# A change to a kernel

A Trainium2 kernel in raw Bass. Each change is traced through the code before it is run; then its result is given, and at the end why.

## The inputs

From the reference program:

~~~python
kernel_name = 'mk_conv_preact_d2_conv_nhwc384_r4_37ca4e'
~~~

The reference program's inputs, by name, type and shape:

~~~text
x: float32 [32, 56, 56, 96]
L0_conv_qkv_w: float32 [288, 96]
L0_conv_qkv_b: float32 [288]
L0_conv_proj_w: float32 [96, 96]
L0_conv_proj_b: float32 [96]
L0_conv_rel_table: float32 [169, 12]
~~~

## The kernel

This version passes the check below. Parts that the changes do not touch are left out, as marked.

~~~python
from contextlib import ExitStack
import numpy as np
import concourse.bass as bass
from concourse import mybir
F32 = mybir.dt.float32
BF16 = mybir.dt.bfloat16
ALU = mybir.AluOpType
ACT = mybir.ActivationFunctionType
AX = mybir.AxisListType
IMAGES, SIDE, C = 32, 56, 96
WIN, SHIFT, HEADS = 7, 3, 12
L = WIN * WIN
D = C // HEADS
UNITS = SIDE // WIN
PAIRS = SIDE // WIN // 2
STEPS = UNITS * PAIRS
TOK = UNITS * L
HQ = 4
HG = HEADS // HQ
HP = HEADS // 2
HALF = HEADS // 2 * L
SC = HEADS * L
VC = 2 * (D + 1)
GRP = 3
EPS = 1e-5
TINY = 1e-36
ROWS2 = 2 * SIDE
TILES = 4
PW = SIDE + 4
GROUPS = SIDE // (2 * TILES)
GTOK = TILES * ROWS2
ALL_UNITS = IMAGES * UNITS
ALL_STEPS = IMAGES * STEPS
ALL_GROUPS = IMAGES * GROUPS
LOADS = UNITS
LOAD_AT, FILL_AT, STATS_AT, HIGH_AT, LOW_AT = -78, -50, -49, -27, -27
QK_AT, V_AT, O_AT, TURN_O_AT, PROJ_AT, X1_AT, X1_STATS_AT = -15, 0, 6, 7, 8, 9, 11
STAGE_AT = -10
QK_AHEAD, X_AHEAD = (1 - QK_AT) // 4, (2 - FILL_AT) // 4
Y_AT, PAIR_AT, FOUR_AT, BOX_AT = 45, 46, 47, 48
SQ_AT, DEEP_AT, WIDE_AT, RATIO_AT, OUT_AT, STORE_AT = 49, 50, 51, 52, 53, 54
NORM1 = dict(aggr=-21, mean=-20, dev=-20, var=-19, root=-19, scale=-18, weights=-16, high=-16, fold=-15)
NORM2 = dict(aggr=39, mean=40, dev=40, var=41, root=41, scale=42)
FIRST_SLOT, END_SLOT = LOAD_AT, STEPS * (IMAGES - 1) + 4 * GROUPS + STORE_AT
K_ID, K_ROLL, K_BAND, K_GRP = 0, 128, 240, 336
K_MASK = 432
K_HALF = K_MASK + 4 * L
K_WIDE = K_HALF + 2
QN = 64 + L
K_PICK = K_WIDE + ROWS2
K_N = K_PICK + QN
def shape_constants():
    k = np.zeros((128, K_N), np.float32)
    k[:, K_ID:K_ID + 128] = np.eye(128)
    for j in range(2 * SIDE):
        k[j // SIDE * SIDE + (j % SIDE + SHIFT) % SIDE, K_ROLL + j] = 1
    for c in range(C):
        k[max(0, c - 10):min(C, c + 10), K_BAND + c] = 1
# ... lines 59 to 68 left out
    for last_row in range(2):
        for last_col in range(2):
            for w in range(2):
# ... lines 72 to 74 left out
                if last_col and w == 1:
                    cut |= region[1][:, None] != region[1][None, :]
                at = K_MASK + (2 * last_row + last_col) * L
                k[64 * w:64 * w + L, at:at + L] = np.where(cut, -100.0, 0.0)
    for h in range(2):
        k[64 * h:64 * h + L, K_HALF + h] = 1
    return k
def units(s, at):
    k = s - at
    return [k // 4] if k % 4 == 0 and 0 <= k // 4 < ALL_UNITS else []
def images(s, at):
    k = s - at
    return [k // STEPS] if k % STEPS == 0 and 0 <= k // STEPS < IMAGES else []
def group_of(k):
    m, v = divmod(k - DEEP_AT // 4, UNITS)
    return GROUPS * m + v if 0 <= m < IMAGES and v < GROUPS else None
def groups(s, at):
    k = s - at
    if k % 4:
        return []
    g = group_of(k // 4 + DEEP_AT // 4)
    return [] if g is None else [g]
def steps(j):
    return [j] if 0 <= j < ALL_STEPS else []
def build(nc, x, wT, bias_row, pT, pb_row, flipped, consts, out):
    ctx = ExitStack()
    with ctx:
        def sb(name, shape, dt=F32):
            return ctx.enter_context(nc.sbuf_tensor(name, shape, dt))
        def psum(name, shape):
            return ctx.enter_context(nc.psum_tensor(name, shape, F32))
        def signal(name):
            return ctx.enter_context(nc.semaphore(name))
        K = sb("K", [128, K_N])
        ident = K[:, K_ID:K_ID + 128]
        roll = K[:, K_ROLL:K_ROLL + 2 * SIDE]
        band = K[0:C, K_BAND:K_BAND + C]
        group = K[0:C, K_GRP:K_GRP + C]
        half_of = K[:, K_HALF:K_HALF + 2]
        pick = K[0:QN, K_PICK:K_PICK + QN]
        wide_count = K[0:ROWS2, K_WIDE:K_WIDE + ROWS2]
        WT = sb("WT", [C + 1, 3 * C])
        DG = sb("DG", [C + 1, C + 1])
        WH = sb("WH", [C + 1, 2 * C], BF16)
        WL = sb("WL", [C + 1, 2 * C], BF16)
        WHV = [sb(f"WHV{i}", [C + 1, C], BF16) for i in range(2)]
        WLV = [sb(f"WLV{i}", [C + 1, C], BF16) for i in range(2)]
        PT = sb("PT", [C + 1, C])
        table = [sb(f"table{i}", [128, SC]) for i in range(4)]
        tok_in = [sb(f"tok_in{i}", [2 * SIDE, 4, C]) for i in range(LOADS)]
        X = [sb(f"X{i}", [C, UNITS * TOK]) for i in range(2)]
        XH = sb("XH", [C + 1, UNITS * TOK + 16], BF16)
        XL = sb("XL", [C + 1, UNITS * TOK + 16], BF16)
        qn = [[sb(f"qn{p}{i}", [C, 2 * TOK], BF16) for i in range(2)] for p in "hl"]
        kn = [[sb(f"kn{p}{i}", [C, 2 * TOK], BF16) for i in range(2)] for p in "hl"]
        QS = [sb(f"QS{i}", [128, HG, 2 * TOK + 16], BF16) for i in range(2)]
        KS = sb("KS", [128, HG, 2 * TOK], BF16)
        KE = [sb(f"KE{i}", [128, HEADS, 2 * TOK], BF16) for i in range(2)]
        V = [sb(f"V{i}", [128, UNITS, HP, 2, D + 1]) for i in range(2)]
        T = [sb(f"T{i}", [128, HEADS, 64]) for i in range(4)]
        MX = [sb(f"MX{i}", [128, HEADS]) for i in range(4)]
        P32 = [sb(f"P32{i}", [128, HEADS, L]) for i in range(3)]
        bias_raw = P32[0][:, :, :].rearrange("p h k -> p (h k)").rearrange("p (k h) -> p k h", h=HEADS)
        rden = sb("rden", [128, PAIRS * HEADS])
        O = [sb(f"O{i}", [128, PAIRS, C]) for i in range(2)]
        OT = sb("OT", [C + 1, TOK])
        X1 = [sb(f"X1{i}", [C, SIDE * SIDE + 8]) for i in range(2)]
        Y = sb("Y", [C, 2 * TILES, PW])
# ... lines 143 to 146 left out
        SQ = sb("SQ", [C, GTOK])
# ... lines 148 to 160 left out
        pO = psum("pO", [128, 512])
        bankA, bankB, bankC = (psum(f"pM{i}", [128, 512]) for i in range(3))
        consts_in = signal("consts_in")
        bias_in = signal("bias_in")
        pool_fills = signal("pool_fills")
        dve_fills = signal("dve_fills")
        ones_ended = signal("ones_ended")
# ... lines 168 to 177 left out
        q_made = signal("q_made")
        k_made = signal("k_made")
# ... lines 180 to 197 left out
        x1_made = signal("x1_made")
        x1_stats = signal("x1_stats")
# ... lines 200 to 203 left out
        PE_LINKS, ACT_LINKS = (3, 2), (14, 11)
        folded = signal("folded")
# ... lines 206 to 220 left out
        def win_order(ap):
            return ap.rearrange("c (w i j) -> c i w j", w=UNITS, i=WIN)
        def image_rows(first, h2, tiles):
            rows = [(first + h2 + 2 * t + SHIFT) % SIDE for t in range(tiles)]
            cut = [t for t in range(1, tiles) if rows[t] < rows[t - 1]]
            edges = [0] + cut + [tiles]
            return [(a, b - a, rows[a]) for a, b in zip(edges[:-1], edges[1:])]
        def unit_runs(u):
            return [(h2, run) for h2 in range(2) for run in image_rows(WIN * u, h2, 4 - h2)]
        def store_runs(v):
            return [(h2, run) for h2 in range(2) for run in image_rows(2 * TILES * v, h2, TILES)]
        def loads_before(U):
            return 16 * sum(len(unit_runs(u % UNITS)) for u in range(U % LOADS, U + 1, LOADS))
        def stores_before(G):
            return 16 + 16 * sum(len(store_runs(k % GROUPS)) for k in range(G % 2, G, 2))
# ... lines 236 to 238 left out
        def _(sp):
            def load(U):
                m, u = divmod(U, UNITS)
                if U >= LOADS:
                    sp.wait_ge(xT_made, U - LOADS + 1)
                for h2, (t, n, row) in unit_runs(u):
                    src = x[m][row:row + 2 * n - 1:2, :, :].rearrange("t w c -> w t c")
                    sp.dma_start(tok_in[U % LOADS][SIDE * h2:SIDE * h2 + SIDE, t:t + n, :], src
                                 ).then_inc(loaded[U % LOADS], 16)
            def stage(S):
                b = S % 2
                sp.wait_ge(kl_made, 2 * S + 2)
                if S:
                    sp.wait_ge(staged, 16 * (3 * HG + HQ) * S)
                for r, part in enumerate((0, 0, 1)):
                    for gq in range(HG):
                        sp.dma_start(KS[r:128:4, gq, :], kn[part][b][32 * gq:32 * gq + 32, :]
                                     ).then_inc(k_stacked, 16)
                sp.wait_ge(ql_made, 2 * S + 2)
                if S >= 2:
                    sp.wait_ge(scores_made, 2 * PAIRS * (S - 1))
                for r, part in enumerate((0, 1, 0)):
                    for gq in range(HG):
                        sp.dma_start(QS[b][r:128:4, gq, 0:2 * TOK], qn[part][b][32 * gq:32 * gq + 32, :]
                                     ).then_inc(staged, 16)
                sp.wait_ge(k_stacked, 16 * 3 * HG * (S + 1))
                for i in range(HQ):
                    rows = slice(32 * i, 32 * i + 32)
                    sp.dma_start(KE[b][rows, i::HQ, :], KS[rows, :, :]).then_inc(staged, 16)
            def store(G):
                m, v = divmod(G, GROUPS)
                sp.wait_ge(out_made, G + 1)
                for h2, (t, n, row) in store_runs(v):
                    dst = out[m][row:row + 2 * n - 1:2, :, :].rearrange("t w c -> w t c")
                    sp.dma_start(dst, tok_out[G % 2][SIDE * h2:SIDE * h2 + SIDE, t:t + n, :]
                                 ).then_inc(stored[G % 2], 16)
            sp.dma_start(K[:, :], consts).then_inc(consts_in, 16)
            for U in range(UNITS):
                load(U)
            sp.dma_start(WT[0:C, :], wT).then_inc(consts_in, 16)
            sp.dma_start(WT[C:C + 1, :], bias_row).then_inc(consts_in, 16)
            sp.dma_start(PT[0:C, :], pT).then_inc(consts_in, 16)
            sp.dma_start(PT[C:C + 1, :], pb_row).then_inc(consts_in, 16)
            for i in range(2):
                sp.dma_start(tok_out[i][0:1, 0, :], pb_row).then_inc(stored[i], 16)
            sp.wait_ge(pool_fills, 1)
            for q in range(L):
                i, j = q // WIN, q % WIN
                src = flipped[WIN - 1 - i:2 * WIN - 1 - i, WIN - 1 - j:2 * WIN - 1 - j, :]
                sp.dma_start(bias_raw[q:q + 65:64, :, :].rearrange("p (i j) h -> p i (j h)", i=WIN),
                             src.rearrange("(o i) j h -> o i (j h)", o=1).broadcast_to([2, WIN, WIN * HEADS])
                             ).then_inc(bias_in, 16)
            sp.wait_ge(dve_fills, len(scores_operands))
            for s in range(FIRST_SLOT, END_SLOT + 1):
                for U in units(s, LOAD_AT):
                    if U >= UNITS:
                        load(U)
                for U in units(s, STAGE_AT - 4):
                    if U % 2:
                        stage(U // 2)
                for G in groups(s, STORE_AT):
                    store(G)
            for i in range(2):
                sp.wait_ge(stored[i], stores_before(ALL_GROUPS + (ALL_GROUPS - i) % 2))
        @block.tensor
        def _(pe):
            def turn_x(U):
                pe.wait_ge(loaded[U % LOADS], loads_before(U))
                k = U - X_AHEAD
                if k >= 0:
                    pe.wait_ge(v_kept, 2 * (k + 1))
                elif U:
                    pe.wait_ge(x_kept, U)
                for t in range(4):
                    n = 2 * SIDE if t < 3 else SIDE
                    mm = pe.transpose(bankA[0:C, 2 * SIDE * t:2 * SIDE * t + n], tok_in[U % LOADS][0:n, t, :],
                                      roll[0:n, 0:n])
                mm.then_inc(xT_made, 1)
            def project(dst, col, u, done):
                xs = slice(TOK * u, TOK * u + TOK)
                pe.matmul(dst[0:C, 0:TOK], WH[:, col:col + C], XH[:, xs], start=True, stop=False)
                pe.matmul(dst[0:C, 0:TOK], WH[:, col:col + C], XL[:, xs], start=False, stop=False)
                pe.matmul(dst[0:C, 0:TOK], WL[:, col:col + C], XH[:, xs], start=False, stop=True
                          ).then_inc(done, 1)
            def qk(U):
                m, u = divmod(U, UNITS)
                if u == 0:
                    pe.wait_ge(folded, 2 * m + 1)
                pe.wait_ge(xl_made, U + 1)
                if U >= QK_AHEAD + 2:
                    pe.wait_ge(x1_made, U - QK_AHEAD - 1)
                elif U:
                    pe.wait_ge(ql_made, U)
                project(bankB, 0, u, q_made)
                G = group_of(U - QK_AHEAD - 1)
                if G is not None:
                    pe.wait_ge(out_made, G + 1)
                elif U:
                    pe.wait_ge(kl_made, U)
                project(bankC, C, u, k_made)
            def values(U):
                m, u = divmod(U, UNITS)
                if u == 0:
                    pe.wait_ge(folded, 2 * m + 2)
                pe.wait_ge(xl_made, min(U + 2, ALL_UNITS) if u < UNITS - 1 else U + 1)
                if U >= 2:
                    pe.wait_ge(o_kept, U - 1)
                else:
                    pe.wait_ge(x_kept, U + X_AHEAD)
                for w in range(2):
                    for p in range(PAIRS):
                        at = TOK * u + L * (2 * p + w)
                        xh, xl = XH[:, at:at + 64], XL[:, at:at + 64]
                        col = (2 * p + w) * C // 2
                        for part, (lhs, rhs) in enumerate(((xh, WHV), (xh, WLV), (xl, WHV))):
                            for h in range(2):
                                wv = rhs[m % 2][:, :].rearrange("c (a h d) -> c a h d", h=2, d=D)
                                mm = pe.matmul(bankA[64 * h:64 * h + 64, col:col + C // 2], lhs, wv[:, :, h, :],
                                               start=(part == 0), stop=(part == 2))
                mm.then_inc(v_made, 1)
            def scores(j):
                U, p = divmod(j, PAIRS)
                u = U % UNITS
                if j % (2 * PAIRS) == 0:
                    pe.wait_ge(staged, 16 * (3 * HG + HQ) * (U // 2 + 1))
                if j:
                    pe.wait_ge(biased, j)
                Q, E = QS[u // 2 % 2], KE[u // 2 % 2]
                for w in range(2):
                    at = TOK * (u % 2) + L * (2 * p + w)
                    for gq, h0, h1 in ((0, 0, 4), (1, 4, 6), (1, 6, 8), (2, 8, 12)):
                        bank, col = divmod(h0 * L, HALF)
                        mm = pe.matmul(pS[64 * w:64 * w + 64, bank, col:col + (h1 - h0) * L],
                                       Q[:, gq, at:at + 64], E[:, h0:h1, at:at + L], start=True, stop=True)
                mm.then_inc(scores_made, 1)
            def turn_scores(j):
                pe.wait_ge(shifted, j + 1)
                if j:
                    pe.wait_ge(p_made, j)
                for h in range(HP):
                    c, at = divmod(h, HP // 2)
                    mm = pe.transpose(pP[:, c, QN * at:QN * at + QN], T[j % 4][0:QN, 2 * h:2 * h + 2, :], pick)
                mm.then_inc(turned, 1)
            def times_v(j):
                U, p = divmod(j, PAIRS)
# ... lines 384 to 388 left out
                for h in range(HP):
                    col = VC * (HP * p + h)
                    for w in range(2):
                        mm = pe.matmul(pO[64 * w:64 * w + L, col:col + VC], P32[j % 3][:, 2 * h + w, :],
                                       V[U % 2][:, 2 * p + w, h, :, :], start=True, stop=True)
                mm.then_inc(pv_made, 1)
            def turn_o(U):
                pe.wait_ge(o_made, U + 1)
                if U + 1 + X_AHEAD < ALL_UNITS:
                    pe.wait_ge(x_kept, U + 2 + X_AHEAD)
                elif U + 1 < ALL_UNITS:
                    pe.wait_ge(v_kept, 2 * (U + 2))
                else:
                    pe.wait_ge(o_kept, U)
                for p in range(PAIRS):
                    mm = pe.transpose(bankA[0:C, QN * p:QN * p + QN], O[U % 2][0:QN, p, :], pick)
                mm.then_inc(oT_made, 1)
            def project_o(U):
                pe.wait_ge(o_kept, U + 1)
                G = group_of(U + 1)
                if G is not None:
                    pe.wait_ge(ratio_made, G + 1)
                elif U + 1 + QK_AHEAD < ALL_UNITS:
                    pe.wait_ge(ql_made, U + 2 + QK_AHEAD)
                pe.matmul(bankB[0:C, 0:TOK], PT[:, :], OT[:, :], start=True, stop=True).then_inc(proj_made, 1)
            def norm_mean(m, which):
                pe.wait_ge(norm_aggr[which], m + 1)
                wait_for_values(m, which, "mean")
                pe.matmul(bankA[0:C, 0:1], group, mv[which][:, 0:1], start=True, stop=True
                          ).then_inc(norm_pe[which], 1)
            def norm_variance(m, which):
                pe.wait_ge(norm_act[which], ACT_LINKS[which] * m + 3)
                pe.matmul(bankA[0:C, 0:1], group, g[which][:, V2:V2 + 1], start=True, stop=True
                          ).then_inc(norm_pe[which], 1)
            def norm_weights(m):
                pe.wait_ge(norm_act[0], ACT_LINKS[0] * m + 12)
                wait_for_values(m, 0, "weights")
                pe.matmul(bankA[0:C + 1, 0:3 * C], DG[:, :], WT[:, :], start=True, stop=True
                          ).then_inc(norm_pe[0], 1)
            def wait_for_values(m, which, link):
                for U in units(STEPS * m + (NORM1, NORM2)[which][link], V_AT):
                    pe.wait_ge(v_kept, 2 * U + 2)
            def wait_for_statistics(s):
                for m in images(s - 1, NORM1["var"]):
                    pe.wait_ge(norm_act[0], ACT_LINKS[0] * m + 5)
                for m in images(s - 1, NORM2["var"]):
                    pe.wait_ge(norm_act[1], ACT_LINKS[1] * m + 5)
                for m in images(s - 2, NORM1["weights"]):
                    pe.wait_ge(folded, 2 * m + 2)
            def deep_squares(G):
                k = STEPS * (G // GROUPS) // 4 + G % GROUPS + DEEP_AT // 4
# ... lines 440 to 446 left out
                for t in range(TILES):
                    mm = pe.matmul(bankB[0:ROWS2, C * t:C * t + C], SQ[:, ROWS2 * t:ROWS2 * t + ROWS2], band,
                                   start=True, stop=True)
                mm.then_inc(csq_made, 1)
            def wide_squares(G):
                pe.wait_ge(csq_kept, G + 1)
                pe.matmul(bankB[0:ROWS2, 0:TILES * C], wide_count, csq[:, :], start=True, stop=True
                          ).then_inc(den_made, 1)
            def deep_y(G):
                k = STEPS * (G // GROUPS) // 4 + G % GROUPS + DEEP_AT // 4
                pe.wait_ge(ybox2_made, G + 1)
                if k + QK_AHEAD < ALL_UNITS:
                    pe.wait_ge(kl_made, k + QK_AHEAD + 1)
                else:
                    pe.wait_ge(out_made, G)
                for t in range(TILES):
                    mm = pe.matmul(bankC[0:ROWS2, C * t:C * t + C], ybox2[:, ROWS2 * t:ROWS2 * t + ROWS2], band,
                                   start=True, stop=True)
                mm.then_inc(num_made, 1)
            def turn_x1(G):
                m, v = divmod(G, GROUPS)
                pe.wait_ge(numt_made, G + 1)
                for t in range(TILES):
                    at = ROWS2 * (TILES * v + t)
                    mm = pe.transpose(bankC[0:ROWS2, C * t:C * t + C], X1[m % 2][0:C, at:at + ROWS2],
                                      ident[0:C, 0:C])
                mm.then_inc(x1T_made, 1)
            pe.wait_ge(consts_in, 16 * 5)
            pe.wait_ge(dve_fills, len(scores_operands) + 1)
# ... lines 476 to 508 left out
        def _(act):
            act.preload_act_table_set("natural_log_exp_and_others")
            def keep_x(U):
                m, u = divmod(U, UNITS)
                act.wait_ge(xT_made, U + 1)
                if U >= 2 * UNITS:
                    act.wait_ge(x1_made, U - 2 * UNITS + 1)
                src = bankA[0:C, 0:TOK].rearrange("c (i w j) -> c i w j", i=WIN, w=UNITS)
                act.activation(win_order(X[m % 2][:, TOK * u:TOK * u + TOK]), src, ACT.Copy).then_inc(x_kept, 1)
            def high_qk(U):
                b, s = U // 2 % 2, slice(TOK * (U % 2), TOK * (U % 2) + TOK)
                act.wait_ge(q_made, U + 1)
                if U >= 4:
                    act.wait_ge(staged, 16 * (3 * HG + HQ) * (U // 2 - 1))
                act.activation(qn[0][b][:, s], bankB[0:C, 0:TOK], ACT.Copy).then_inc(qh_made, 1)
                act.wait_ge(k_made, U + 1)
                act.activation(kn[0][b][:, s], bankC[0:C, 0:TOK], ACT.Copy).then_inc(kh_made, 1)
            def keep_v(U):
                act.wait_ge(v_made, U + 1)
                if U >= 2:
                    act.wait_ge(pv_made, PAIRS * (U - 1))
                for h in range(2):
                    ps = slice(64 * h, 64 * h + L)
                    act.activation(V[U % 2][ps, :, :, h, 0:D],
                                   bankA[ps, 0:PAIRS * C].rearrange("p (w a d) -> p w a d", w=UNITS, d=D), ACT.Copy
                                   ).then_inc(v_kept, 1)
            def exponentials(j):
                act.wait_ge(turned, j + 1)
                if j >= 3:
                    act.wait_ge(pv_made, j - 2)
                src = pP[:, :, 0:3 * QN].rearrange("p c (a q) -> p c a q", q=QN)[:, :, :, 0:2 * L]
                act.activation(P32[j % 3][:, :, :].rearrange("p (c a w) q -> p c a (w q)", c=2, w=2), src, ACT.Exp
                               ).then_inc(p_made, 1)
            def keep_o(U):
                act.wait_ge(oT_made, U + 1)
                if U:
                    act.wait_ge(proj_made, U)
                src = bankA[0:C, 0:PAIRS * QN].rearrange("c (a q) -> c a q", q=QN)[:, :, 0:2 * L]
                act.activation(OT[0:C, :].rearrange("c (a q) -> c a q", q=2 * L), src, ACT.Copy
                               ).then_inc(o_kept, 1)
            def norm_link(m, which, k, ins):
                ins.then_inc(norm_act[which], 1)
                act.wait_ge(norm_act[which], ACT_LINKS[which] * m + k)
            def norm_deviation(m, which):
                gw = g[which]
                act.wait_ge(norm_pe[which], PE_LINKS[which] * m + 1)
                norm_link(m, which, 1, act.activation(gw[:, MINUS_MEAN:MINUS_MEAN + 1], bankA[0:C, 0:1], ACT.Copy,
                                                      scale=-1.0))
                norm_link(m, which, 2, act.activation(gw[:, DEV:DEV + 1], bankA[0:C, 0:1], ACT.Identity,
                                                      scale=-1.0, bias=mv[which][:, 0:1]))
                norm_link(m, which, 3, act.activation(gw[:, V2:V2 + 1], gw[:, DEV:DEV + 1], ACT.Identity,
                                                      scale=gw[:, DEV:DEV + 1], bias=mv[which][:, 1:2]))
            def norm_root(m, which):
                gw = g[which]
                act.wait_ge(norm_pe[which], PE_LINKS[which] * m + 2)
                norm_link(m, which, 4, act.activation(gw[:, VE:VE + 1], bankA[0:C, 0:1], ACT.Identity,
                                                      bias=epsilon[:, 0:1]))
                norm_link(m, which, 5, act.activation(gw[:, LN:LN + 1], bankA[0:C, 0:1], ACT.Ln,
                                                      bias=epsilon[:, 0:1]))
            def norm_scale(m, which):
                gw = g[which]
                def col(i):
                    return gw[:, i:i + 1]
                norm_link(m, which, 6, act.activation(col(R0), col(LN), ACT.Exp, scale=-0.5))
                norm_link(m, which, 7, act.activation(col(SQR), col(R0), ACT.Square))
                norm_link(m, which, 8, act.activation(col(SQV), col(SQR), ACT.Identity, scale=col(VE)))
                norm_link(m, which, 9, act.activation(col(NW), col(SQV), ACT.Identity, scale=-0.5,
                                                      bias=one_half[:, 0:1]))
                if which and m:
                    act.wait_ge(sq_made, GROUPS * m)
                norm_link(m, which, 10, act.activation(col(RS), col(R0), ACT.Identity, scale=col(NW)))
                if which:
                    norm_link(m, 1, 11, act.activation(col(NB), col(MINUS_MEAN), ACT.Identity, scale=col(RS)))
                else:
                    norm_link(m, 0, 11, act.activation(DG[0:C, C:C + 1], col(MINUS_MEAN), ACT.Identity,
                                                       scale=col(RS)))
                    norm_link(m, 0, 12, act.activation(DG[0:C, 0:C], ident[0:C, 0:C], ACT.Identity, scale=col(RS)))
            def high_weights(m):
                act.wait_ge(norm_pe[0], PE_LINKS[0] * m + 3)
                if m:
                    act.wait_ge(k_made, UNITS * m)
                norm_link(m, 0, 13, act.activation(WH[:, :], bankA[0:C + 1, 0:2 * C], ACT.Copy))
                if m >= 2:
                    act.wait_ge(v_made, UNITS * (m - 1))
                norm_link(m, 0, 14, act.activation(WHV[m % 2][:, :], bankA[0:C + 1, 2 * C:3 * C], ACT.Copy))
            def normalise(G):
                m, v = divmod(G, GROUPS)
                x1 = X1[m % 2][:, GTOK * v:GTOK * v + GTOK].rearrange("c (r w) -> c r w", w=SIDE)
                if v == 0:
                    act.wait_ge(wrapped, (UNITS + 1) * (m + 1))
                if G:
                    act.wait_ge(ybox_step, 3 * G)
                act.activation(Y[:, :, 2:2 + SIDE], x1, ACT.Identity,
                               bias=g[1][:, NB:NB + 1], scale=g[1][:, RS:RS + 1]).then_inc(y_made, 1)
            def square(G):
                m, v = divmod(G, GROUPS)
                if G:
                    act.wait_ge(csq_made, G)
                act.activation(SQ[:, :], X1[m % 2][:, GTOK * v:GTOK * v + GTOK], ACT.Square,
                               bias=g[1][:, NB:NB + 1], scale=g[1][:, RS:RS + 1]).then_inc(sq_made, 1)
            def square_box(G):
                act.wait_ge(ybox_step, 3 * G + 3)
                if G:
                    act.wait_ge(num_made, G)
                act.activation(ybox2[:, :], ybox[:, :], ACT.Square).then_inc(ybox2_made, 1)
            def keep_squares(G):
                act.wait_ge(csq_made, G + 1)
                if G:
                    act.wait_ge(den_made, G)
                act.activation(csq[:, :], bankB[0:ROWS2, 0:TILES * C], ACT.Copy).then_inc(csq_kept, 1)
            def invert(G):
                act.wait_ge(den_made, G + 1)
                if G:
                    act.wait_ge(numt_made, G)
                act.activation(rd[:, :], bankB[0:ROWS2, 0:TILES * C], ACT.Ln, bias=tiny[0:ROWS2, 0:1]
                               ).then_inc(ln_made, 1)
                act.wait_ge(ln_made, G + 1)
                act.activation(rd[:, :], rd[:, :], ACT.Exp, scale=-1.0).then_inc(rd_made, 1)
            act.wait_ge(ones_ended, 1)
            act.wait_ge(dve_setup, 3)
            for s in range(FIRST_SLOT, END_SLOT + 1):
                for U in units(s, V_AT):
                    keep_v(U)
                for G in groups(s, SQ_AT):
                    square(G)
                for G in groups(s, Y_AT):
                    normalise(G)
                for U in units(s, FILL_AT):
                    keep_x(U)
                for U in units(s, TURN_O_AT):
# ... lines 639 to 659 left out
        def _(dve):
            def add_bias(j):
                U, p = divmod(j, PAIRS)
                dve.wait_ge(scores_made, j + 1)
                if j >= 4:
                    dve.wait_ge(turned, j - 3)
                tab = table[2 * (U % UNITS == UNITS - 1) + (p == PAIRS - 1)]
                dve.tensor_tensor(T[j % 4][:, :, 0:L].rearrange("p (b h) k -> p b h k", b=2),
                                  pS[:, :, 0:HALF].rearrange("p b (h k) -> p b h k", k=L),
                                  tab[:, :].rearrange("p (b h k) -> p b h k", b=2, k=L), ALU.add
                                  ).then_inc(biased, 1)
            def maximum(j):
                dve.wait_ge(biased, j + 1)
                dve.tensor_reduce(MX[j % 4][:, :], T[j % 4][:, :, 0:L],
                                  AX.X, ALU.max).then_inc(maxed, 1)
            def low_q(U):
                b, s = U // 2 % 2, slice(TOK * (U % 2), TOK * (U % 2) + TOK)
                dve.wait_ge(qh_made, U + 1)
                dve.tensor_tensor(qn[1][b][:, s], bankB[0:C, 0:TOK], qn[0][b][:, s], ALU.subtract
                                  ).then_inc(ql_made, 1)
            def low_k(U):
                b, s = U // 2 % 2, slice(TOK * (U % 2), TOK * (U % 2) + TOK)
                dve.wait_ge(kh_made, U + 1)
                dve.tensor_tensor(kn[1][b][:, s], bankC[0:C, 0:TOK], kn[0][b][:, s], ALU.subtract
                                  ).then_inc(kl_made, 1)
            got = pO[:, 0:PAIRS * HP * VC].rearrange("p (a d) -> p a d", d=D + 1)
            def invert_sums(U):
                dve.wait_ge(pv_made, PAIRS * U + PAIRS)
                if U:
                    dve.wait_ge(o_made, U)
                dve.reciprocal(rden[:, :], got[:, :, D]).then_inc(rden_made, 1)
            def divide_o(U):
                dve.wait_ge(rden_made, U + 1)
                if U >= 2:
                    dve.wait_ge(oT_made, U - 1)
                dve.tensor_tensor(O[U % 2][:, :, :].rearrange("p a (h d) -> p (a h) d", d=D), got[:, :, 0:D],
                                  rden[:, :].unsqueeze(2).broadcast_to([128, PAIRS * HEADS, D]), ALU.mult
                                  ).then_inc(o_made, 1)
            def add_residual(U):
                m, u = divmod(U, UNITS)
                dve.wait_ge(proj_made, U + 1)
                if m >= 2:
                    dve.wait_ge(x1T_made, GROUPS * (m - 2) + min(u, GROUPS - 1) + 1)
                dst = X1[m % 2][0:C, TOK * u + SHIFT:TOK * u + SHIFT + TOK].rearrange("c (i w j) -> c i w j", i=WIN, j=WIN)
                src = bankB[0:C, 0:TOK].rearrange("c (w i j) -> c i w j", w=UNITS, i=WIN)
                dve.tensor_tensor(dst, src, win_order(X[m % 2][:, TOK * u:TOK * u + TOK]), ALU.add
                                  ).then_inc(x1_made, 1)
            def stats_of_x1(U):
                m, u = divmod(U, UNITS)
                dve.wait_ge(x1_made, U + 1)
                dve.bn_stats(stats[1][:, u, :], X1[m % 2][0:C, TOK * u + SHIFT:TOK * u + SHIFT + TOK]
                             ).then_inc(x1_stats, 1)
            def stats_of_x(U):
                m, u = divmod(U, UNITS)
                dve.wait_ge(x_kept, U + 1)
                dve.bn_stats(stats[0][:, u, :], X[m % 2][:, TOK * u:TOK * u + TOK]).then_inc(x_stats, 1)
            def norm_mean(m, which):
                dve.wait_ge((x_stats, x1_stats)[which], UNITS * (m + 1))
                if m:
                    dve.wait_ge(norm_act[which], ACT_LINKS[which] * m)
                dve.bn_aggr(mv[which][:, :], stats[which][:, :, :].rearrange("c u s -> c (u s)")
                            ).then_inc(norm_aggr[which], 1)
            def fold(m):
                dve.wait_ge(norm_act[0], ACT_LINKS[0] * m + 14)
                dve.tensor_tensor(WL[:, :], bankA[0:C + 1, 0:2 * C], WH[:, :], ALU.subtract).then_inc(folded, 1)
                dve.tensor_tensor(WLV[m % 2][:, :], bankA[0:C + 1, 2 * C:3 * C], WHV[m % 2][:, :], ALU.subtract
                                  ).then_inc(folded, 1)
            def scale_squares(G):
                dve.wait_ge(rd_made, G + 1)
                dve.scalar_tensor_tensor(out=bankB[0:ROWS2, 0:TILES * C], in0=bankB[0:ROWS2, 0:TILES * C], scalar=TINY,
                                         in1=rd[:, :], op0=ALU.add, op1=ALU.mult).then_inc(dent_made, 1)
            def scale_boxes(G):
                dve.wait_ge(num_made, G + 1)
                if G:
                    dve.wait_ge(out_made, G)
                dve.scalar_tensor_tensor(out=numt[:, :], in0=bankC[0:ROWS2, 0:TILES * C], scalar=TINY,
                                         in1=rd[:, :], op0=ALU.add, op1=ALU.mult).then_inc(numt_made, 1)
            def ratio(G):
                dve.wait_ge(dent_made, G + 1)
                dve.wait_ge(numt_made, G + 1)
                dve.scalar_tensor_tensor(out=numt[:, :], in0=bankB[0:ROWS2, 0:TILES * C], scalar=-2.0, in1=numt[:, :],
                                         op0=ALU.add, op1=ALU.mult).then_inc(ratio_made, 1)
            def result(G):
                dve.wait_ge(x1T_made, G + 1)
                dve.wait_ge(ratio_made, G + 1)
                dve.wait_ge(stored[G % 2], stores_before(G))
                dve.tensor_tensor(tok_out[G % 2][:, :, :].rearrange("p t c -> p (t c)"),
                                  bankC[0:ROWS2, 0:TILES * C], numt[:, :], ALU.subtract).then_inc(out_made, 1)
            def setup_link(k, ins):
                ins.then_inc(dve_setup, 1)
                dve.wait_ge(dve_setup, k)
            def make_tables():
                dve.wait_ge(bias_in, 16 * L)
                setup_link(8, dve.tensor_copy(table[0][:, :].rearrange("p (h k) -> p h k", h=HEADS),
                                              bias_raw[:, :, :].rearrange("p k h -> p h k")))
                for i, t in enumerate((3, 2, 1, 0)):
                    mask = K[:, K_MASK + L * t:K_MASK + L * t + L].unsqueeze(1).broadcast_to([128, HEADS, L])
                    setup_link(9 + i, dve.tensor_tensor(
                        table[t][:, :].rearrange("p (h k) -> p h k", h=HEADS),
                        table[0][:, :].rearrange("p (h k) -> p h k", h=HEADS), mask, ALU.add))
# ... lines 760 to 765 left out
            dve.memset(epsilon[:, :], EPS).then_inc(dve_setup, 1)
            dve.memset(one_half[:, :], 1.5).then_inc(dve_setup, 1)
            setup_link(4, dve.tensor_scalar(WT[:, 0:C], WT[:, 0:C], float(D) ** -0.5, None, ALU.mult))
            for b in range(2):
                setup_link(5 + b, dve.tensor_copy(
                    V[b][:, :, :, :, D].rearrange("p w a h -> p (w a) h"),
                    half_of.unsqueeze(1).broadcast_to([128, UNITS * HP, 2])))
            setup_link(7, dve.tensor_copy(DG[C:C + 1, :], K[C:C + 1, K_ID:K_ID + C + 1]))
            for s in range(FIRST_SLOT, END_SLOT + 1):
                if s == -2:
                    make_tables()
                for m in images(s, NORM1["fold"]):
                    fold(m)
                for j in steps(s + 1):
                    add_bias(j)
                for U in units(s, X1_AT):
                    add_residual(U)
                for U in units(s, QK_AT + 1):
                    low_k(U)
                for U in units(s, STATS_AT):
                    stats_of_x(U)
                for j in steps(s + 1):
                    maximum(j)
                for G in groups(s, RATIO_AT):
                    scale_squares(G)
                    scale_boxes(G)
                    ratio(G)
                for G in groups(s, OUT_AT):
                    result(G)
                for U in units(s, QK_AT):
                    low_q(U)
                for U in units(s, O_AT):
                    invert_sums(U)
                    divide_o(U)
                for U in units(s, X1_AT):
                    if U % UNITS == UNITS - 1:
                        stats_of_x1(U)
                for U in units(s, X1_STATS_AT):
                    if U % UNITS < UNITS - 1:
                        stats_of_x1(U)
                for m in images(s, NORM1["aggr"]):
                    norm_mean(m, 0)
                for m in images(s, NORM2["aggr"]):
                    norm_mean(m, 1)
        @block.gpsimd
        def _(pool):
            def high_x(U):
                m, u = divmod(U, UNITS)
                s = slice(TOK * u, TOK * u + TOK)
                pool.wait_ge(x_kept, U + 1)
                if m:
                    pool.wait_ge(v_made, U - UNITS + 1)
                pool.tensor_copy(XH[0:C, s], X[m % 2][:, s]).then_inc(xh_made, 1)
            def low_x(U):
                m, u = divmod(U, UNITS)
                s = slice(TOK * u, TOK * u + TOK)
                pool.wait_ge(xh_made, U + 1)
                pool.tensor_tensor(XL[0:C, s], X[m % 2][:, s], XH[0:C, s], ALU.subtract).then_inc(xl_made, 1)
            def pairs_of_y(G):
                pool.wait_ge(y_made, G + 1)
                pool.tensor_tensor(y2[:, :, 0:SIDE + 3], Y[:, :, 0:SIDE + 3], Y[:, :, 1:SIDE + 4], ALU.add
                                   ).then_inc(ybox_step, 1)
            def fours_of_y(G):
                pool.wait_ge(ybox_step, 3 * G + 1)
                pool.tensor_tensor(y4[:, :, :], y2[:, :, 0:SIDE], y2[:, :, 2:SIDE + 2], ALU.add
                                   ).then_inc(ybox_step, 1)
            def box(G):
                pool.wait_ge(ybox_step, 3 * G + 2)
                if G:
                    pool.wait_ge(ybox2_made, G)
                pool.tensor_tensor(ybox[:, :].rearrange("c (r w) -> c r w", w=SIDE), y4[:, :, :],
                                   Y[:, :, 4:SIDE + 4], ALU.add).then_inc(ybox_step, 1)
            def wrap(U):
# ... lines 839 to 842 left out
                if U:
                    pool.wait_ge(wrapped, (UNITS + 1) * m + u)
                n = WIN if u < UNITS - 1 else WIN - 1
                pool.tensor_copy(of_row[:, WIN * u:WIN * u + n, 0:SHIFT], after[:, WIN * u:WIN * u + n, 0:SHIFT]
                                 ).then_inc(wrapped, 1)
                if n < WIN:
                    end = SIDE * SIDE
                    pool.wait_ge(wrapped, (UNITS + 1) * m + UNITS)
                    pool.tensor_copy(X1[m % 2][0:C, end - SIDE:end - SIDE + SHIFT], X1[m % 2][0:C, end:end + SHIFT]
                                     ).then_inc(wrapped, 1)
            def shift(j):
                pool.wait_ge(maxed, j + 1)
                t = T[j % 4][:, :, 0:L]
                pool.tensor_tensor(t, t, MX[j % 4][:, :].unsqueeze(2).broadcast_to([128, HEADS, L]),
                                   ALU.subtract).then_inc(shifted, 1)
            zero = [P32[0], XL, V[0], V[1], T[0], T[1], T[2], T[3], O[0], O[1], Y]
            one = [XH, OT]
            for t in zero:
                pool.memset(t[tuple([slice(None)] * len(t.shape))], 0.0).then_inc(pool_fills, 1)
            for t in one:
                pool.memset(t[tuple([slice(None)] * len(t.shape))], 1.0).then_inc(pool_fills, 1)
            pool.wait_ge(pool_fills, len(zero) + len(one))
            pool.memset(XH[0:C, UNITS * TOK:], 0.0).then_inc(ones_ended, 1)
            for s in range(FIRST_SLOT, END_SLOT + 1):
                for G in groups(s, BOX_AT):
                    box(G)
                for j in steps(s + 1):
                    shift(j)
                for G in groups(s, PAIR_AT):
                    pairs_of_y(G)
                for G in groups(s, FOUR_AT):
                    fours_of_y(G)
                for U in units(s, HIGH_AT):
                    high_x(U)
                for U in units(s, LOW_AT):
                    low_x(U)
                for U in units(s, X1_STATS_AT + 1):
# ... lines 880 to 884 left out
def kernel(x, L0_conv_qkv_w, L0_conv_qkv_b, L0_conv_proj_w, L0_conv_proj_b, L0_conv_rel_table):
# ... lines 886 to 896 left out
    }
    nc = bacc.Bacc("TRN2", target_bir_lowering=False, num_devices=1)
    args = [nc.dram_tensor(k, a.shape, mybir.dt.from_np(a.dtype), kind="ExternalInput").ap()
            for k, a in arrays.items()]
    out = nc.dram_tensor("out", (IMAGES, SIDE, SIDE, C), F32, kind="ExternalOutput").ap()
# ... lines 902 to 905 left out
~~~

## The check

Each version is built for the chip and then run in the instruction-level simulator with its race detector on. The run must end, and the outputs must be finite and agree with the reference within bounds. A version can fail by a data race, a semaphore race, a deadlock, NaN or inf, wrong values, a read of memory that it has not written, or a refusal by the build. The simulator fills memory that was never written with NaN and refuses most reads of bytes that still belong to an earlier tile.

## Change 1, to the kernel above

~~~diff
--- before.py
+++ after.py
@@ -33,14 +33,14 @@
 ALL_STEPS = IMAGES * STEPS
 ALL_GROUPS = IMAGES * GROUPS
 LOADS = UNITS
-LOAD_AT, FILL_AT, STATS_AT, HIGH_AT, LOW_AT = -78, -50, -49, -27, -27
+LOAD_AT, FILL_AT, STATS_AT, HIGH_AT, LOW_AT = -82, -54, -53, -27, -27
 QK_AT, V_AT, O_AT, TURN_O_AT, PROJ_AT, X1_AT, X1_STATS_AT = -15, 0, 6, 7, 8, 9, 11
 STAGE_AT = -10
 QK_AHEAD, X_AHEAD = (1 - QK_AT) // 4, (2 - FILL_AT) // 4
-Y_AT, PAIR_AT, FOUR_AT, BOX_AT = 45, 46, 47, 48
-SQ_AT, DEEP_AT, WIDE_AT, RATIO_AT, OUT_AT, STORE_AT = 49, 50, 51, 52, 53, 54
-NORM1 = dict(aggr=-21, mean=-20, dev=-20, var=-19, root=-19, scale=-18, weights=-16, high=-16, fold=-15)
-NORM2 = dict(aggr=39, mean=40, dev=40, var=41, root=41, scale=42)
+Y_AT, PAIR_AT, FOUR_AT, BOX_AT = 49, 50, 51, 52
+SQ_AT, DEEP_AT, WIDE_AT, RATIO_AT, OUT_AT, STORE_AT = 53, 54, 55, 56, 57, 58
+NORM1 = dict(aggr=-25, mean=-24, dev=-24, var=-23, root=-23, scale=-22, weights=-20, high=-20, fold=-19)
+NORM2 = dict(aggr=43, mean=44, dev=44, var=45, root=45, scale=46)
 FIRST_SLOT, END_SLOT = LOAD_AT, STEPS * (IMAGES - 1) + 4 * GROUPS + STORE_AT
 K_ID, K_ROLL, K_BAND, K_GRP = 0, 128, 240, 336
 K_MASK = 432
@@ -115,8 +115,8 @@
         wide_count = K[0:ROWS2, K_WIDE:K_WIDE + ROWS2]
         WT = sb("WT", [C + 1, 3 * C])
         DG = sb("DG", [C + 1, C + 1])
-        WH = sb("WH", [C + 1, 2 * C], BF16)
-        WL = sb("WL", [C + 1, 2 * C], BF16)
+        WH = [sb(f"WH{i}", [C + 1, 2 * C], BF16) for i in range(2)]
+        WL = [sb(f"WL{i}", [C + 1, 2 * C], BF16) for i in range(2)]
         WHV = [sb(f"WHV{i}", [C + 1, C], BF16) for i in range(2)]
         WLV = [sb(f"WLV{i}", [C + 1, C], BF16) for i in range(2)]
         PT = sb("PT", [C + 1, C])
@@ -273,6 +273,7 @@
                     sp.dma_start(dst, tok_out[G % 2][SIDE * h2:SIDE * h2 + SIDE, t:t + n, :]
                                  ).then_inc(stored[G % 2], 16)
             sp.dma_start(K[:, :], consts).then_inc(consts_in, 16)
+            sp.wait_ge(pool_fills, LOADS)
             for U in range(UNITS):
                 load(U)
             sp.dma_start(WT[0:C, :], wT).then_inc(consts_in, 16)
@@ -281,7 +282,7 @@
             sp.dma_start(PT[C:C + 1, :], pb_row).then_inc(consts_in, 16)
             for i in range(2):
                 sp.dma_start(tok_out[i][0:1, 0, :], pb_row).then_inc(stored[i], 16)
-            sp.wait_ge(pool_fills, 1)
+            sp.wait_ge(pool_fills, LOADS + 1)
             for q in range(L):
                 i, j = q // WIN, q % WIN
                 src = flipped[WIN - 1 - i:2 * WIN - 1 - i, WIN - 1 - j:2 * WIN - 1 - j, :]
@@ -310,15 +311,14 @@
                 elif U:
                     pe.wait_ge(x_kept, U)
                 for t in range(4):
-                    n = 2 * SIDE if t < 3 else SIDE
-                    mm = pe.transpose(bankA[0:C, 2 * SIDE * t:2 * SIDE * t + n], tok_in[U % LOADS][0:n, t, :],
-                                      roll[0:n, 0:n])
+                    at = 2 * SIDE * t
+                    mm = pe.transpose(bankA[0:C, at:at + 2 * SIDE], tok_in[U % LOADS][:, t, :], roll[0:2 * SIDE, :])
                 mm.then_inc(xT_made, 1)
-            def project(dst, col, u, done):
+            def project(dst, col, m, u, done):
                 xs = slice(TOK * u, TOK * u + TOK)
-                pe.matmul(dst[0:C, 0:TOK], WH[:, col:col + C], XH[:, xs], start=True, stop=False)
-                pe.matmul(dst[0:C, 0:TOK], WH[:, col:col + C], XL[:, xs], start=False, stop=False)
-                pe.matmul(dst[0:C, 0:TOK], WL[:, col:col + C], XH[:, xs], start=False, stop=True
+                pe.matmul(dst[0:C, 0:TOK], WH[m % 2][:, col:col + C], XH[:, xs], start=True, stop=False)
+                pe.matmul(dst[0:C, 0:TOK], WH[m % 2][:, col:col + C], XL[:, xs], start=False, stop=False)
+                pe.matmul(dst[0:C, 0:TOK], WL[m % 2][:, col:col + C], XH[:, xs], start=False, stop=True
                           ).then_inc(done, 1)
             def qk(U):
                 m, u = divmod(U, UNITS)
@@ -329,13 +329,13 @@
                     pe.wait_ge(x1_made, U - QK_AHEAD - 1)
                 elif U:
                     pe.wait_ge(ql_made, U)
-                project(bankB, 0, u, q_made)
+                project(bankB, 0, m, u, q_made)
                 G = group_of(U - QK_AHEAD - 1)
                 if G is not None:
                     pe.wait_ge(out_made, G + 1)
                 elif U:
                     pe.wait_ge(kl_made, U)
-                project(bankC, C, u, k_made)
+                project(bankC, C, m, u, k_made)
             def values(U):
                 m, u = divmod(U, UNITS)
                 if u == 0:
@@ -348,12 +348,12 @@
                 for w in range(2):
                     for p in range(PAIRS):
                         at = TOK * u + L * (2 * p + w)
-                        xh, xl = XH[:, at:at + 64], XL[:, at:at + 64]
+                        xh, xl = XH[:, at:at + L], XL[:, at:at + L]
                         col = (2 * p + w) * C // 2
                         for part, (lhs, rhs) in enumerate(((xh, WHV), (xh, WLV), (xl, WHV))):
                             for h in range(2):
                                 wv = rhs[m % 2][:, :].rearrange("c (a h d) -> c a h d", h=2, d=D)
-                                mm = pe.matmul(bankA[64 * h:64 * h + 64, col:col + C // 2], lhs, wv[:, :, h, :],
+                                mm = pe.matmul(bankA[64 * h:64 * h + L, col:col + C // 2], lhs, wv[:, :, h, :],
                                                start=(part == 0), stop=(part == 2))
                 mm.then_inc(v_made, 1)
             def scores(j):
@@ -585,9 +585,9 @@
                     norm_link(m, 0, 12, act.activation(DG[0:C, 0:C], ident[0:C, 0:C], ACT.Identity, scale=col(RS)))
             def high_weights(m):
                 act.wait_ge(norm_pe[0], PE_LINKS[0] * m + 3)
-                if m:
-                    act.wait_ge(k_made, UNITS * m)
-                norm_link(m, 0, 13, act.activation(WH[:, :], bankA[0:C + 1, 0:2 * C], ACT.Copy))
+                if m >= 2:
+                    act.wait_ge(k_made, UNITS * (m - 1))
+                norm_link(m, 0, 13, act.activation(WH[m % 2][:, :], bankA[0:C + 1, 0:2 * C], ACT.Copy))
                 if m >= 2:
                     act.wait_ge(v_made, UNITS * (m - 1))
                 norm_link(m, 0, 14, act.activation(WHV[m % 2][:, :], bankA[0:C + 1, 2 * C:3 * C], ACT.Copy))
@@ -721,7 +721,7 @@
                             ).then_inc(norm_aggr[which], 1)
             def fold(m):
                 dve.wait_ge(norm_act[0], ACT_LINKS[0] * m + 14)
-                dve.tensor_tensor(WL[:, :], bankA[0:C + 1, 0:2 * C], WH[:, :], ALU.subtract).then_inc(folded, 1)
+                dve.tensor_tensor(WL[m % 2][:, :], bankA[0:C + 1, 0:2 * C], WH[m % 2][:, :], ALU.subtract).then_inc(folded, 1)
                 dve.tensor_tensor(WLV[m % 2][:, :], bankA[0:C + 1, 2 * C:3 * C], WHV[m % 2][:, :], ALU.subtract
                                   ).then_inc(folded, 1)
             def scale_squares(G):
@@ -778,20 +778,20 @@
                     fold(m)
                 for j in steps(s + 1):
                     add_bias(j)
+                for G in groups(s, RATIO_AT):
+                    scale_squares(G)
+                    scale_boxes(G)
+                    ratio(G)
                 for U in units(s, X1_AT):
                     add_residual(U)
+                for G in groups(s, OUT_AT):
+                    result(G)
                 for U in units(s, QK_AT + 1):
                     low_k(U)
                 for U in units(s, STATS_AT):
                     stats_of_x(U)
                 for j in steps(s + 1):
                     maximum(j)
-                for G in groups(s, RATIO_AT):
-                    scale_squares(G)
-                    scale_boxes(G)
-                    ratio(G)
-                for G in groups(s, OUT_AT):
-                    result(G)
                 for U in units(s, QK_AT):
                     low_q(U)
                 for U in units(s, O_AT):
@@ -855,7 +855,7 @@
                 t = T[j % 4][:, :, 0:L]
                 pool.tensor_tensor(t, t, MX[j % 4][:, :].unsqueeze(2).broadcast_to([128, HEADS, L]),
                                    ALU.subtract).then_inc(shifted, 1)
-            zero = [P32[0], XL, V[0], V[1], T[0], T[1], T[2], T[3], O[0], O[1], Y]
+            zero = [*tok_in, P32[0], XL, V[0], V[1], T[0], T[1], T[2], T[3], O[0], O[1], Y]
             one = [XH, OT]
             for t in zero:
                 pool.memset(t[tuple([slice(None)] * len(t.shape))], 0.0).then_inc(pool_fills, 1)
~~~

### Trace

1. Hunks in diff order.
   - Slots: LOAD/FILL/STATS go 4 earlier. Y through STORE and all of NORM2 go 4 later, and all of NORM1 goes 4 earlier. X_AHEAD and DEEP_AT // 4 follow.
   - WH and WL become pairs (SBUF, bf16).
   - SP: the first loads wait `pool_fills` at LOADS, the bias loads at LOADS + 1.
   - turn_x: the fourth transpose takes 112 rows (bankA columns 336:448).
   - project and its two callers in qk take `m` and use WH/WL[m % 2].
   - values: 49 stationary columns and 49 output rows in bankA.
   - high_weights: WH[m % 2], with a looser `k_made` wait.
   - fold: WL[m % 2].
   - DVE loop: the ratio block and result move up.
   - Pool: tok_in is zero-filled first.

2. Constants. UNITS = 8, PAIRS = 4, STEPS = 32, GROUPS = 7, TOK = 392. X_AHEAD = (2 + 54) // 4 = 14 (was 13), QK_AHEAD stays 4, DEEP_AT // 4 = 13 (was 12).

3. Does the fill rotation of bankA still line up? turn_x(14) has k = 0 and waits `v_kept` 2. keep_v(0) is slot 0 and keep_x(14) is slot 56 - 54 = 2. turn_o(U) waits `x_kept` U + 16, that is unit U + 15, at slot 4U + 6, before slot 4U + 7. values(1) waits `x_kept` 15, unit 14, slot 2, before slot 4. The chain fill, turn_o, values keeps its phase.

4. X reuse. keep_x(16) is slot 10 and waits `x1_made` 1. add_residual(0) is slot 9, an earlier slot on DVE. It reads X[0] at unit 0 and its increment is on that read. This also holds for the middle unit 100: slot 346 against add_residual(84) at slot 345.

5. tok_in. Eight memsets come first in `zero`, each raising `pool_fills`. SP waits for 8 before any load, so the zeros precede the DMA data. P32[0] is the ninth fill, which matches `LOADS + 1` for the bias_raw loads. The h2 = 1 loads write only t = 0..2, so rows 56:112 of t = 3 stay zero through later reloads. The transpose reads 112 rows, all written, against roll[0:112, 0:112]. Column 448 is below 512 fp32, so the bank holds it.

6. values. The outputs are partitions 0:49 and 64:113. keep_v reads `slice(64 * h, 64 * h + L)`, exactly those. `start=(part == 0)` on each half clears bits only in the quadrants that half writes. Earlier columns are complete by then, because all three parts of a column block finish before the next block.

7. WH pair. high_weights(2) writes WH[0] after `k_made >= 8`, so every qk of image 0 has completed both projections. For WL, fold waits `norm_act[0]` 14m + 14, which follows that wait on ACT. The added space is 2 × 384 = 768 bytes per partition. The printed tensors total about 191,000 bytes before the growth, and the left-out ones appear to be near 15,000 judging by their uses. That stays below roughly 208 KiB, though some declarations are left out.

8. DVE order. The ratio block lies in slots ≡ 0 mod 4. project_o(U) waits ratio of group_of(U + 1). For U = 12 that is G = 0 at slot 56, and project_o(12) serves add_residual(12) at slot 57. DVE reaches ratio first, so there is no cycle. result(0) at slot 57 waits `x1T_made`, which turn_x1 gives after `numt_made` from slot 56. No circular wait appears in the printed lines.

9. Statistics slots against each other, modulo 32.
   - Old NORM1: mean 12, var 13, scale 14, weights 16, fold 17. Old NORM2: mean 8, var 9, scale 10.
   - New NORM1: aggr 7, mean 8, var 9, scale 10, weights and high 12, fold 13. New NORM2: aggr 11, mean 12, var 13, scale 14.
   - So NORM1 weights now shares slot 12 with NORM2 mean. With real numbers, NORM1 for m = 2 has weights at 64 - 20 = 44 and fold at 45. NORM2 for m = 0 has mean and dev at 44 and var at 45.

10. Both use bankA. `pe.matmul(bankA[0:C + 1, 0:3 * C], DG[:, :], WT[:, :], ...)` writes columns 0:288. `pe.matmul(bankA[0:C, 0:1], group, mv[which][:, 0:1], ...)` writes column 0, inside that range. Does a wait separate them?
    - norm_weights(2) waits `norm_act[0]` 14·2 + 12 = 40 and, through wait_for_values, `v_kept` 24 for unit 11.
    - norm_mean(0, 1) waits `norm_aggr[1]` 1, raised by DVE in slot 43, and the same `v_kept` 24. Neither names `folded` nor the reader of the other result.

11. Could the left-out PE loop order save it? Its text is untouched, so both possible orders are tried.
    - Weights first: the mean matmul may write bankA column 0 before high_weights reads `bankA[0:C + 1, 0:2 * C]` on ACT. It may also come before fold's read in slot 45 on DVE. DVE raises `norm_aggr[1]` before it reaches fold, so that wait cannot imply fold. Column 0 belongs to the q weights, so a clobber would also damage WH or WL.
    - Mean first: the weights matmul rewrites column 0 while norm_deviation(0, 1) reads `bankA[0:C, 0:1]` twice on ACT. Nothing in norm_weights waits `norm_act[1]`.

12. Does wait_for_statistics close it? `images(s - 2, NORM1["weights"])` gives `folded` 2m + 2 only at slot 46 for m = 2. `images(s - 1, NORM2["var"])` also acts at slot 46. Neither acts at slot 44. Before the change no other bankA statistics matmul fell between weights (48) and its fold (49), so a wait two slots later sufficed. Now norm_variance(0, 1) at slot 45 is a second writer. Its `norm_act[1]` 3 wait orders it after three ACT deviation links, not after DVE's fold.

13. Are these conflicts in hardware terms too? The Trainium skill's PSUM page says that two engines on one bank × quadrant at once collide whatever the columns, and that a semaphore has to guard the bank. Partitions 0:96 are common to all these accesses.

14. Remaining places. norm_scale(m, 1) at 32m + 46 waits `sq_made` 7m, and the last square of image m - 1 is at 32m + 45 on the same ACT, so that closes. Input stats of image m end at slot 32m - 25, and aggr follows stats_of_x in the DVE body at that slot. The next image's stats start at 32m - 21. Parts of deep_squares, times_v, wrap, kernel and shape_constants are left out and are not needed here.

15. Weighing. The buffer, fill and count changes close. The moved schedules put the NORM1 weights product and the NORM2 mean of image m - 2 in bankA in one slot with no semaphore that holds the second write for the first one's reader, whichever PE order is used. Wrong values could follow, but the unordered access is met first, near slot 44. A data race on bankA is forecast. The residual doubt is an unseen wait in the left-out PE loop.

Verdict before the run: it fails with a data race (chance of passing: 7 in 100).

### Result

The version failed with a data race.

~~~text
RaceCondition: Single-core race (core 0)
READ(stats1) without proper synchronization with prior op WRITE(stats1) which is DVE instruction #208, but this READ is only synchronized with DVE instructions through #205.
Prior Instruction I-72854 : DVE BNStats wait:S[x1_made]>=9 out=[dt.float32@stats1_set:[[48, 96], [1, 6]]] in=[dt.float32@X11_set+3:[[3144, 96], [1, 392]]]  update:S[x1_stats]++1
Current Instruction I-72856 : DVE BNStatsAggregate wait:S[x1_stats]>=8 out=[dt.float32@mv1_set:[[2, 96], [1, 2]]] in=[dt.float32@stats1_set:[[48, 96], [1, 48]]]  update:S[norm2_aggr]++1
~~~

## Trying a fix

The message is not about bankA. The write, waiting `x1_made` 9, is `stats_of_x1(8)`, which fills block 0 of stats1 at slot 11 + 32 = 43. The read, waiting `x1_stats` 8, is `norm_mean(0, 1)`, moved by `aggr=43` into that slot and later in the DVE body. Image 1's statistics thus replace image 0's first, and count 8 does not cover that ninth write. Unit 7's statistics come at slot 37, so the aggregate must fall between; 39 restores the old spacing. Steps 9 to 12 name a second slip: NORM1 weights share slot 44 with NORM2 mean. Weights at -16 and fold at -15 take a free window. Scale must be -18, so that its links likely follow `keep_x(9)` there before the first weights product overwrites bankA.

~~~diff
--- before.py
+++ after.py
@@ -40,6 +40,6 @@
 Y_AT, PAIR_AT, FOUR_AT, BOX_AT = 49, 50, 51, 52
 SQ_AT, DEEP_AT, WIDE_AT, RATIO_AT, OUT_AT, STORE_AT = 53, 54, 55, 56, 57, 58
-NORM1 = dict(aggr=-25, mean=-24, dev=-24, var=-23, root=-23, scale=-22, weights=-20, high=-20, fold=-19)
-NORM2 = dict(aggr=43, mean=44, dev=44, var=45, root=45, scale=46)
+NORM1 = dict(aggr=-25, mean=-24, dev=-24, var=-23, root=-23, scale=-18, weights=-16, high=-16, fold=-15)
+NORM2 = dict(aggr=39, mean=44, dev=44, var=45, root=45, scale=46)
 FIRST_SLOT, END_SLOT = LOAD_AT, STEPS * (IMAGES - 1) + 4 * GROUPS + STORE_AT
 K_ID, K_ROLL, K_BAND, K_GRP = 0, 128, 240, 336
~~~

At slot 39 the aggregate follows unit 7's statistics and precedes unit 8's. Modulo 32, bankA statistics now use windows 8 to 9, 12 to 13 and 16 to 17, one product chain in each. NORM2 scale stays at 46, after the last square of the previous image at 45. No space or count changes. The group phase, from slot 53 on with its reordered DVE block, has not yet been exercised, and left-out loops could hide another wait. A pass is more likely than not. Chance of passing: 69 in 100.

The patched version passed the check.

The pass confirms that the aggregate at slot 39 closes the `stats1` pair; the patched version was not run on a chip. The patch cures that fault. The bankA half was never run alone, so it is not proven, and it returns NORM1's scale, weights, high and fold to their old slots.

"Scale must be -18" is too strong: -17 also lies between `keep_x(9)` and the weights. Its need rests on the left-out ACT loop. "From slot 53 on" is wrong: `Y_AT` starts the group work at 49.

## Why change 1 failed

A wait for a count orders a reader after the writes that the count includes, and not after one that raises the semaphore past it. A later write to the same buffer that is issued ahead of the reader on its engine stays unordered, as the message reports for two VectorE instructions. Before the change, the next image's first write came four slots after the aggregation and waited for `x1_made` 9, raised at slot 41, between the two.

A chip could be harmed. VectorE's queue is strict FIFO, so the next image's write is issued first. If it lands before the aggregation reads entry 0, one of the eight entries aggregated for the first image is that of a spatial slice of the second. A write that lands later would spare it, and nothing in the code fixes which happens. The Trainium skill's VectorE page says that a same-engine read-after-write without a semaphore is unsafe, and its measured cases read the old data.

The trace in hindsight. The right outcome came by a wrong cause: the trace blamed bankA, while the message names `stats1`. Step 15 decided it and is false: "the unordered access is met first, near slot 44". The reported pair lies one slot earlier. Step 10 noted that `norm_aggr[1]` is raised "in slot 43" without computing the slot of unit 8's statistics. Step 14 tested the reuse of the input statistics (-25 against -21) but not that of the x1 statistics. Steps 11 and 12 rest partly on the left-out PE loop, and no run reported the bankA overlap. The patched version does not share the slot: weights for m = 2 move to 48, and NORM2 mean for m = 0 stays at 44.

To carry over. When a consumer of a single per-image buffer is moved later in a slot schedule, compute the slot where the next image first rewrites that buffer, and check that the rewrite comes after the read, by a wait or an explicit drain. A wait that counted the rewrite as well would order the pair, but the consumer would then read the wrong image's entry.
